# A change to a kernel

A Trainium2 kernel in raw Bass. Each change is traced through the code before it is run; then its result is given, and at the end why.

## The inputs

From the reference program:

~~~python
kernel_name = 'mk_lm_tower_d2_tok_ids768_r4_55d991'
~~~

The reference program's inputs, by name, type and shape:

~~~text
x: int32 [32, 128]
mask_BS_i1_0: int32 [32, 128]
L0_tok_tok_w: float32 [30522, 192]
L0_tok_pos_w: float32 [128, 192]
L0_tok_type_w: float32 [2, 192]
L0_tok_gamma: float32 [192]
L0_tok_beta: float32 [192]
L0_attn_Wq: float32 [192, 192]
L0_attn_Wk: float32 [192, 192]
L0_attn_Wv: float32 [192, 192]
L0_ffn_phi: float32 [64, 16, 192]
L0_ffn_ln_g: float32 [64, 192]
L0_ffn_ln_b: float32 [64, 192]
L0_ffn_w1: float32 [64, 192, 384]
L0_ffn_b1: float32 [64, 384]
L0_ffn_w2: float32 [64, 384, 192]
L0_ffn_b2: float32 [64, 192]
L1_attn_w_qkv: float32 [576, 192]
L1_attn_w_proj: float32 [192, 192]
L1_attn_b_proj: float32 [192]
L1_ffn_router_w: float32 [192, 8]
L1_ffn_w1: float32 [8, 192, 768]
L1_ffn_b1: float32 [8, 768]
L1_ffn_w2: float32 [8, 768, 192]
L1_ffn_b2: float32 [8, 192]
~~~

## The kernel

This version passes the check below. Parts that the changes do not touch are left out, as marked.

~~~python
from contextlib import ExitStack
import concourse.bass as bass
from concourse import mybir
import numpy as np
F32 = mybir.dt.float32
F32R = mybir.dt.float32r
I32 = mybir.dt.int32
ALU = mybir.AluOpType
ACT = mybir.ActivationFunctionType
AX_X = mybir.AxisListType.X
ds = bass.ds
P = 128
NB = 32
D = 192
DR = D - P
# ... lines 16 to 33 left out
def even(ap):
    return group4(ap).rearrange("p (i two) n -> p i two n", two=2)[:, :, 0, :]
def odd(ap):
# ... lines 37 to 46 left out
def turn_blocks(pe, main, rest, rows, ident, turned):
    for j in range(GB):
        last = pe.transpose(main[:, j * P:(j + 1) * P], main_of(rows, j), ident[:])
    last.then_inc(turned, 1)
    for i in range(2):
        last = pe.transpose(rest[:, i * P:(i + 1) * P], rest_of(rows, i), ident[:])
    last.then_inc(turned, 1)
def round_rest(act, stacked, rest):
    two = rest.rearrange("p (i n) -> p i n", i=2)
    act.activation(even(stacked[0:DR]), two[0:DR], ACT.Copy)
    return act.activation(odd(stacked[DR:P]), two[DR:P], ACT.Copy)
def less_rounded(dve, stacked, rest):
    two = rest.rearrange("p (i n) -> p i n", i=2)
    dve.tensor_tensor(even(stacked[DR:P]), two[0:DR], even(stacked[0:DR]).bitcast(F32), ALU.subtract)
    return dve.tensor_tensor(odd(stacked[0:DR]), two[DR:P], odd(stacked[DR:P]).bitcast(F32), ALU.subtract)
def matmuls(pe, out, pairs, **kw):
    for n, (w, m) in enumerate(pairs):
        last = pe.matmul(out, w, m, start=n == 0, stop=n == len(pairs) - 1, **kw)
    return last
def keep_busy(pe, T, out, n):
    for _ in range(n):
        pe.matmul(out, T["spare"][:, 0:P], T["spare"][:], start=True, stop=True)
# ... lines 69 to 90 left out
class Alloc:
# ... lines 92 to 95 left out
    def sem(self, name):
        self.sems.append(self.nc.alloc_semaphore(name))
# ... lines 98 to 101 left out
def tower_program(nc, ins, out):
    with ExitStack() as ctx:
        al = Alloc(nc, ctx)
        T = {}
        T["ident"] = al.sb("ident", [P, P])
        T["h"] = al.sb("h_all", [P, NB, D])
# ... lines 108 to 110 left out
        T["bank"] = ctx.enter_context(nc.psum_tensor("bank", [P, 8, 512], F32))
        T["xs"] = nc.dram_tensor("slot_sums", [NS, NB, 1 + D], F32, kind="Internal").ap()
        T["lg"] = nc.dram_tensor("slot_logits", [NB, P, NC, P], F32, kind="Internal").ap()
        T["nm_rows"] = nc.dram_tensor("token_neg_max_rows", [NB, P], F32, kind="Internal").ap()
        T["nm"] = al.sb("token_neg_max", [P, NB])
        T["ys"] = nc.dram_tensor("slot_outputs", [NS, NB, D], F32, kind="Internal").ap()
# ... lines 117 to 121 left out
        with ExitStack() as c1:
            small = ExpertLoads(Alloc(nc, c1), al, "e0", NE0, H0, T["xs"].rearrange("s b d -> (s b) d"),
                                ins["w1_0"], ins["b1_0"], ins["w2_0"], (ins["ln_g"], ins["ln_b"]))
            with ExitStack() as c2:
# ... lines 126 to 130 left out
                for n, shape in (("M", [P, 2, D]), ("Wv", [P, 2, D]),
                                 ("causal", [P, P]), ("pos0", [P, D]), ("dtype", [P, D]),
                                 ("maskf", [P, NB]), ("gamma", [P, D]), ("beta", [P, D]),
                                 ("phiT0", [P, NS]), ("phiT1", [P, NS])):
                    T[n] = a2.sb(n, shape)
                T["ids"] = a2.sb("ids", [P, NB], I32)
                T["phi_norm"] = a2.sb("phi_norm", [P, 2, SP_E])
                tower_sems = tower_phase(nc, ins, T, small)
            with ExitStack() as c3:
# ... lines 140 to 143 left out
                with ExitStack() as c4:
                    large = ExpertLoads(Alloc(nc, c4), al, "e1", NE1, H1, T["xm"], ins["w1_1"], ins["b1_1"],
                                        ins["w2_1"], slots=early.slots)
                    large.xf, large.xhi, large.xlo, large.xst = small.xf, small.xhi, small.xlo, small.xst
# ... lines 148 to 150 left out
class ExpertLoads:
    def __init__(self, sb_of, sem_of, name, n_exp, hid, rows, w1, b1T, w2, ln=None, slots=None):
        sb = lambda n, *a: sb_of.sb(f"{name}_{n}", *a)
        sem = lambda n: sem_of.sem(f"{name}_{n}")
        self.n_exp, self.hid, self.MT = n_exp, hid, hid // P
        self.src, self.w1, self.b1T, self.w2, self.ln = rows, w1, b1T, w2, ln
        self.w1raw = [sb(f"w1raw{u}", [P, 2, hid]) for u in range(2)]
        self.w2s = [sb(f"w2_{u}", [P, self.MT, D]) for u in range(2)]
        self.b1s = sb("b1", [P, self.MT, n_exp])
# ... lines 160 to 162 left out
        if ln is not None:
            self.sums = [sb(f"slot_sums{u}", [P, 4, 1 + D]) for u in range(2)]
            self.lng, self.lnb = sb("ln_gain", [P, 2, n_exp]), sb("ln_shift", [P, 2, n_exp])
            self.rows_wide = [sb(f"rows{u}", [P, 4, D + DR]) for u in range(2)]
# ... lines 167 to 169 left out
            self.xhi = [sb(f"x_hi{u}", [P, 2, 512], F32R) for u in range(2)]
            self.xlo = [sb(f"x_lo{u}", [P, 512], F32R) for u in range(2)]
            self.xst = [sb(f"x_hi_over_lo{u}", [P, 512], F32R) for u in range(2)]
            self.w1hi, self.w1lo = [[sb(f"w1{part}0", [P, 2, hid], F32R)] for part in ("hi", "lo")]
# ... lines 174 to 180 left out
        else:
            parts = [w[:, 0:2 * hid].bitcast(F32R).rearrange("p (k h) -> p k h", k=2) for w in slots]
            self.w1hi = [sb("w1hi0", [P, 2, hid], F32R), parts[0]]
            self.w1lo = [sb("w1lo0", [P, 2, hid], F32R), parts[1]]
# ... lines 185 to 188 left out
    def load_rows(self, sp, n, u):
        x = self.src[ds(n * 4 * P, 4 * P), :].rearrange("(p j) d -> p j d", j=4)
        sp.dma_start(self.rows[u][:, 0:4:2, :], x[:, 0:4:2, TAG:]).then_inc(self.rows_in[u], 16)
        sp.dma_start(self.rows[u][:, 1:4:2, DR:], x[:, 1:4:2, TAG:TAG + P]).then_inc(self.rows_in[u], 16)
        sp.dma_start(self.rows[u][:, 1:4:2, 0:DR], x[:, 1:4:2, TAG + P:]).then_inc(self.rows_in[u], 16)
    def load_w1(self, sp, n, u):
        w = self.w1[ds(n, 1), :, :].rearrange("a d h -> (a d) h")
        sp.dma_start(self.w1raw[u][:, 0, :], w[0:P]).then_inc(self.w1_in[u], 16)
        sp.dma_start(self.w1raw[u][0:DR, 1, :], w[P:D]).then_inc(self.w1_in[u], 16)
        sp.dma_start(self.w1raw[u][DR:P, 1, :], w[P:D]).then_inc(self.w1_in[u], 16)
    def load_w2(self, sp, n, u):
        sp.dma_start(self.w2s[u][:], self.w2[ds(n, 1), :, :].rearrange("a (k p) d -> p (a k) d", p=P)
                     ).then_inc(self.w2_in[u], 16)
    def load_small(self, sp):
        if self.ln is not None:
            for t, g in ((self.lng, self.ln[0]), (self.lnb, self.ln[1])):
                sp.dma_start(t[:, 0, :], g[0:P]).then_inc(self.small_in, 16)
                sp.dma_start(t[0:DR, 1, :], g[P:D]).then_inc(self.small_in, 16)
                sp.dma_start(t[DR:P, 1, :], g[P:D]).then_inc(self.small_in, 16)
# ... lines 208 to 230 left out
    def first_turn(self, pe, u, banks, ident):
        pe.wait_ge(self.normed, u + 1)
        past(pe, self.x_taken, 2 * u)
        turn_blocks(pe, banks[0], banks[1], self.rows[u], ident, self.turned)
    def first_take(self, act, u, banks):
        if u == 0:
            act.wait_ge(self.small_in, 16 * 7)
        for k, c in enumerate((4 * P, 2 * P)):
# ... lines 239 to 243 left out
        act.activation(self.xhi[u][:, 0, :], self.xf[:, 0, :], ACT.Copy)
        round_rest(act, self.xst[u], self.xf[:, 1, 0:2 * P]).then_inc(self.x_hi_ready, 1)
    def first_w1_hi(self, act):
        act.wait_ge(self.w1_in[0], 48)
        act.activation(self.w1hi[0][:], self.w1raw[0][:], ACT.Copy).then_inc(self.w1_hi_ready, 1)
    def first_split(self, dve):
        dve.wait_ge(self.x_hi_ready, 1)
        dve.tensor_tensor(self.xlo[0][:], self.xf[:, 0, :], self.xhi[0][:, 0, :].bitcast(F32), ALU.subtract)
        less_rounded(dve, self.xst[0], self.xf[:, 1, 0:2 * P]).then_inc(self.x_split, 1)
        dve.wait_ge(self.w1_hi_ready, 1)
        dve.tensor_tensor(self.w1lo[0][:], self.w1raw[0][:], self.w1hi[0][:].bitcast(F32), ALU.subtract
# ... lines 255 to 260 left out
class CombineLoads:
    def __init__(self, sb_of, sem_of, T, ins):
        sb, sem = sb_of.sb, sem_of.sem
        self.T, self.ins = T, ins
# ... lines 265 to 269 left out
        self.rank, self.numbers = sb("rank", [P, NE1]), sb("token_numbers", [P, NB])
# ... lines 271 to 286 left out
    def first_outputs(self, sp, stored):
        for u in range(2):
            sp.wait_ge(stored[u], 16 * (NE0 - NE0 // NC) // 2)
        for b in range(2):
            self.load_outputs(sp, b, slice(0, NC - 1), self.ys_in)
    def last_outputs(self, sp):
        for u in range(2):
            sp.wait_ge(self.stored[u], 16 * NE0 // 2)
        for b in range(2):
            self.load_outputs(sp, b, slice(NC - 1, NC), self.ys_last_in)
    def sync(self, sp, stored):
        ins = self.ins
        self.stored = stored
        for k, rows in ((0, slice(0, P)), (1, slice(0, DR)), (1, slice(DR, P))):
# ... lines 301 to 326 left out
def tower_phase(nc, ins, T, small):
    with ExitStack() as ctx:
        al = Alloc(nc, ctx)
        sb, sem = al.sb, lambda n: al.sem(f"tower_{n}")
        bank, ident, h, half = T["bank"], T["ident"], T["h"], T["half"]
        ids = T["ids"]
        maski, type0, type1 = sb("maski", [P, NB], I32), sb("type0", [P, D]), sb("type1", [P, D])
        WqT0, WqT1 = sb("WqT0", [P, D + DR]), sb("WqT1", [DR, D + DR])
        Mhi, Mlo = sb("M_hi", [P, 2, P], F32R), sb("M_lo", [P, 2, P], F32R)
        M_rest = sb("M_rest_hi_and_lo", [P, 2, 2 * DR], F32R)
        Wvhi, Wvlo = sb("Wv_hi", [P, 2, D], F32R), sb("Wv_lo", [P, 2, D], F32R)
        M_hi_ready, M_split, Wv_hi_ready, Wv_split = sem("M_hi_ready"), sem("M_split"), sem("Wv_hi_ready"), sem("Wv_split")
        WkT0, WkT1 = sb("WkT0", [P, D]), sb("WkT1", [DR, D])
# ... lines 340 to 354 left out
        xThi, xTlo = small.xhi[0], small.xlo[0]
        xTboth, xT_hi_ready, xT_split = small.xst[0], sem("xT_hi_ready"), sem("xT_split")
# ... lines 357 to 362 left out
        v_done, v_took = sem("v_product"), sem("v_took")
# ... lines 364 to 384 left out
        nm_rows = sb("token_max_rows", [NB, P])
# ... lines 386 to 407 left out
        with nc.Block() as block:
            @block.sync
            def _(sp):
# ... lines 411 to 417 left out
                sp.dma_start(T["Wv"][0:DR, 1, :], ins["Wv"][P:D]).then_inc(wv_in, 16)
                sp.dma_start(T["Wv"][DR:P, 1, :], ins["Wv"][P:D]).then_inc(wv_in, 16)
                sp.dma_start(T["phiT0"][:], ins["phiT"][0:P]).then_inc(phi_in, 16)
                sp.dma_start(T["phiT1"][0:DR], ins["phiT"][P:D]).then_inc(phi_in, 16)
                sp.dma_start(T["phiT1"][DR:P], ins["phiT"][P:D]).then_inc(phi_in, 16)
# ... lines 423 to 448 left out
            def _(pool):
# ... lines 450 to 482 left out
                pool.memset(ident[:], 0.0).then_inc(consts, 1)
                pool.memset(T["causal"][:], 0.0).then_inc(consts, 1)
                pool.wait_ge(consts, 4)
                pool.affine_select(out=ident[:], in_=ident[:], compare_op=ALU.not_equal, fill=1.0, base=0,
# ... lines 487 to 493 left out
            def _(dve):
# ... lines 495 to 512 left out
                def embed(e, s):
# ... lines 514 to 518 left out
                    if s == 1:
# ... lines 520 to 522 left out
                        if e == 0:
                            dve.wait_ge(M_hi_ready, 1)
                            dve.tensor_tensor(Mlo[:], T["M"][:, :, 0:P], Mhi[:].bitcast(F32), ALU.subtract)
                            dve.tensor_tensor(M_rest[:, :, DR:], T["M"][:, :, P:D], M_rest[:, :, 0:DR].bitcast(F32),
# ... lines 527 to 550 left out
                def attn(a, s):
                    if s == 0:
                        dve.wait_ge(xT_hi_ready, a + 1)
                        past(dve, v_done, 2 * a)
# ... lines 555 to 573 left out
                def slot_input(x, s):
# ... lines 575 to 577 left out
                    if s == 1:
# ... lines 579 to 581 left out
                        for j in range(GB):
                            places = ((slice(1, 1 + D), slice(0, D)),) if j % 2 == 0 else (
                                (slice(DR, D), slice(0, P)), (slice(0, DR), slice(P, D)))
# ... lines 585 to 668 left out
                dve.memset(T["minus_upper"][0:DR, :], 0.0)
                dve.memset(T["minus_upper"][DR:P, :], -1.0)
# ... lines 671 to 676 left out
                dve.memset(zero[:, :, 1:2], float(NB * P)).then_inc(zeroed, 1)
# ... lines 678 to 684 left out
            def _(act):
# ... lines 686 to 699 left out
                act.activation(M_rest[:, :, 0:DR], T["M"][:, :, P:D], ACT.Copy).then_inc(M_hi_ready, 1)
# ... lines 701 to 705 left out
                def evict(e_before, e, a, x, s):
                    if s == 7 and e is not None:
                        past(act, v_done, 2 * e)
# ... lines 709 to 725 left out
                    if s == 4 and a is not None:
                        past(act, av_done, 2 * a)
                        take(v_done, 2 * a + 1, v[:, 0:2, :], pair(b4), v_took)
                    if s == 5 and a is not None:
                        take(v_done, 2 * a + 2, v[:, 2:4, :], pair(b7), v_took)
                    if s == 6 and a is not None:
                        take(pT_done, a + 1, pT[:], b7, pT_took)
                def exps(n):
                    act.wait_ge(col_max, n + 1)
                    past(act, turned, n - 1)
                    for j in range(GB):
                        js = slice(j * P, (j + 1) * P)
# ... lines 738 to 782 left out
                act.activation(nm_rows[:], b5[0:NB, 0:P], ACT.Copy).then_inc(nm_rows_ready, 1)
            @block.tensor
            def _(pe):
                idle_bank = bank[:, 2, :]
                pe.wait_ge(T["spare_set"], 1)
                keep_busy(pe, T, idle_bank, 14)
# ... lines 789 to 793 left out
                keep_busy(pe, T, idle_bank, 48)
                def turn_x(e, k):
# ... lines 796 to 802 left out
                    for j in range(GB):
                        last = pe.transpose(b5[:, j * P:(j + 1) * P], xn[:, j, k * P:(k + 1) * P], ident[:])
# ... lines 805 to 818 left out
                def scores(a):
                    pe.wait_ge(q_took, 2 * a + 2)
                    for j in range(GB):
                        c = slice(j * P, (j + 1) * P)
                        last = matmuls(pe, b7[:, c], [(qT0[:, c], xT[:, 0, c]), (qT1[:, c], xT[:, 1, c])])
                    last.then_inc(score_done, 1)
                def values(a, k):
# ... lines 826 to 829 left out
                    for j in range(2):
                        js = slice((2 * k + j) * P, (2 * k + j + 1) * P)
# ... lines 832 to 834 left out
                    last.then_inc(v_done, 1)
                def turn_probs(a):
                    pe.wait_ge(v_took, 2 * a + 2)
                    pe.wait_ge(exp_done, a + 1)
                    for j in range(GB):
                        last = pe.transpose(b7[:, j * P:(j + 1) * P], ex[:, j, :], ident[:])
                    last.then_inc(pT_done, 1)
                def attend(a, k):
                    pe.wait_ge(pT_took, a + 1)
                    for j in range(2):
                        js = slice((2 * k + j) * P, (2 * k + j + 1) * P)
# ... lines 846 to 848 left out
                def turn_x3(x, k):
# ... lines 850 to 855 left out
                    for j in range(GB if k == 0 else 2):
                        last = pe.transpose(b5[:, j * P:(j + 1) * P], (main_of, rest_of)[k](x3[x % 3], j, 1), ident[:])
                    last.then_inc(x3T_done, 1)
                def turn_max(f):
                    pe.wait_ge(run_max_ready, (f + 1) * (NC - 1))
                    pe.wait_ge(xT_took, 2 * min(f + 4, NG))
                    for j in range(GB):
                        js = slice(j * P, (j + 1) * P)
                        last = pe.transpose(b5[:, js], run_max[:, f % 2, js], ident[:])
                    last.then_inc(mT_done, 1)
                def logits_of(n):
# ... lines 867 to 873 left out
                    cs = slice(c * P, (c + 1) * P)
# ... lines 875 to 878 left out
                def turn_weights(n):
                    pe.wait_ge(exped, n + 1)
                    past(pe, disp_ready, n)
                    for j in range(GB):
                        js = slice(j * P, (j + 1) * P)
                        last = pe.transpose(b1[:, js], ls[:, n % 2, js], ident[:])
# ... lines 885 to 892 left out
                def slot(t, s, e, a, x, n0, n1, n2, f):
                    if (a == 0 and s != 1) or (a == 1 and s in (0, 2, 4)):
                        keep_busy(pe, T, idle_bank, 6 if (s, a) in ((0, 0), (5, 0), (0, 1)) else 3)
# ... lines 896 to 921 left out
                    if t == LAST and s in (6, 7):
                        small.first_turn(pe, s - 6, (b4, b7), ident)
                    if t == LAST and s == 6:
                        keep_busy(pe, T, b5, 6)
                each_slot(slot)
                keep_busy(pe, T, bank[:, 6, :], 4)
                pe.wait_ge(nm_ready, NG)
                pe.transpose(b5[0:NB, 0:P], T["nm"][:], ident[:]).then_inc(nm_turned, 1)
                keep_busy(pe, T, bank[:, 6, :], 4)
        return al
def past(eng, sem, value, wait=None):
    if not isinstance(value, int) or value > 0:
        if wait:
            wait(eng, sem, value)
        else:
            eng.wait_ge(sem, value)
def expert_phase(nc, T, name, L, dst, b2, act_fn, sem_of, routed_to=None, then=None):
    n_exp, hid, MT, src, ln = L.n_exp, L.hid, L.MT, L.src, L.ln
    turns = n_exp // 2
    routed = routed_to is not None
    halves = 2 if routed else 1
    with ExitStack() as ctx:
        sb = lambda n, *a: Alloc(nc, ctx).sb(f"{name}_{n}", *a)
        sem = lambda n: sem_of.sem(f"{name}_{n}")
        bank, ident = T["bank"], T["ident"]
# ... lines 947 to 952 left out
        w1raw, w2s, b1s = L.w1raw, L.w2s, L.b1s
        if routed:
            w1hi, w1lo = L.w1hi, L.w1lo
        else:
            w1hi = [L.w1hi[0], sb("w1hi1", [P, 2, hid], F32R)]
            w1lo = [L.w1lo[0], sb("w1lo1", [P, 2, hid], F32R)]
        b2s = [sb(f"b2_{u}", [P, D]) for u in range(2)]
        stage = [sb(f"stage{u}", [P, 4, D]) for u in range(2)]
        ysum = [sb(f"ysum{u}", [P, 4, D]) for u in range(2)] if routed else stage
        xf, xhi, xlo, xst = L.xf, L.xhi, L.xlo, L.xst
        if routed:
# ... lines 964 to 966 left out
        hf, loaded = sb("h_full", [P, MT, 512]), sb("table_loaded", [P, 1])
# ... lines 968 to 971 left out
        w1_done, w2_done = sem("w1_product"), sem("w2_product")
        acted, y_added = sem("acted"), sem("y_added")
        if routed:
# ... lines 975 to 979 left out
        def hbank(u, m):
            return bank[:, 2 + (u * MT + m) % 2, :]
        def in_quarters(n):
            return routed and isinstance(n, int) and n == n_exp - 1
        def quarter(j):
            return bank[:, 4 + j, 0:D]
        def ybank(u):
            return bank[:, 4 + 2 * u:6 + 2 * u, 0:2 * D]
# ... lines 988 to 993 left out
        with nc.Block() as block:
            @block.sync
            def _(sp):
# ... lines 997 to 1006 left out
                def load_w2(n, u):
                    past(sp, w2_done, halves * (n - 1))
                    L.load_w2(sp, n, u)
                def turn(i):
                    for u in range(2):
                        n = i * 2 + u
                        if ln is not None and (not isinstance(n, int) or n + 4 < n_exp):
                            load_rows(n + 4, u)
                        if not isinstance(n, int) or n + 3 < n_exp:
                            load_w1(n + 3, 1 - u)
                        if ln is None and (not isinstance(n, int) or n + 4 < n_exp):
                            load_rows(n + 4, u)
                        if not isinstance(n, int) or n + 2 < n_exp:
# ... lines 1020 to 1023 left out
                if not routed:
# ... lines 1025 to 1030 left out
                if routed:
# ... lines 1032 to 1046 left out
            if routed:
                @block.gpsimd
                def _(pool):
                    def turn(i):
                        for u in range(2):
                            n = i * 2 + u
                            for j in range(4):
# ... lines 1054 to 1057 left out
                                pool.indirect_dma_start(
                                    out=routed_to,
                                    out_offset=bass.IndirectOffsetOnAxis(ap=numbers[u][:, j, :], axis=0),
                                    in_=ysum[u][:, j, :], in_offset=None, bounds_check=NB * P - 1,
                                    oob_is_err=False, compute_op=ALU.add).then_inc(stored[u], 16)
                    each_pair(pool, turn)
            @block.tensor
            def _(pe):
                def turn_rows(n, u):
                    if ln is not None:
                        pe.wait_ge(normed, n + 1)
                    else:
                        pe.wait_ge(rows_in[u], 48 * (n // 2 + 1) if isinstance(n, int) else (n - u) * 24 + 48)
                    past(pe, x_taken, 2 * n)
                    turn_blocks(pe, bank[:, 0, :], bank[:, 1, :], rows[u], ident, turned)
                def turn(i):
                    for u in range(2):
                        n = i * 2 + u
                        pe.wait_ge(x_split, n + 1)
                        pe.wait_ge(w1_split, n + 1)
                        for m in range(MT):
                            past(pe, acted, n * MT + m - 1)
                            ms = slice(m * P, (m + 1) * P)
                            matmuls(pe, hbank(u, m), [
                                (w1hi[u][:, 0, ms], xhi[u][:, 0, :]), (w1lo[u][:, 0, ms], xhi[u][:, 0, :]),
                                (w1hi[u][:, 0, ms], xlo[u][:]), (w1hi[u][:, 1, ms], xst[u][:]),
                                (w1lo[u][:, 1, ms], xst[u][:])]).then_inc(w1_done, 1)
                        rows_last = not routed and isinstance(n, int) and n == 0
                        if not rows_last and (not isinstance(n, int) or n + 2 < n_exp):
                            turn_rows(n + 2, u)
                        pe.wait_ge(w2_in[u], 16 * (i + 1))
                        past(pe, y_added, halves * (n if in_quarters(n) else n - 1))
                        for j in range(4):
                            js = slice(j * P, (j + 1) * P)
                            y = quarter(j) if in_quarters(n) else ybank(u)[:, j // 2, (j % 2) * D:(j % 2 + 1) * D]
                            for k in range(MT):
                                if j == 0:
                                    pe.wait_ge(acted, n * MT + k + 1)
                                last = pe.matmul(y, hf[:, k, js], w2s[u][:, k, :], start=k == 0, stop=k == MT - 1)
                            if in_quarters(n) or (j + 1) % (4 // halves) == 0:
                                last.then_inc(w2_done, 1)
                        if rows_last:
                            turn_rows(n + 2, u)
                if routed:
                    idle_bank = bank[:, 7, :]
                    keep_busy(pe, T, idle_bank, 4)
                    turn_rows(0, 0)
                    keep_busy(pe, T, idle_bank, 4)
                    turn_rows(1, 1)
                each_pair(pe, turn)
                if not routed:
                    keep_busy(pe, T, hbank(0, 0), 8)
            @block.scalar
            def _(act):
# ... lines 1112 to 1118 left out
                def w1_hi(n, u, i):
                    act.wait_ge(w1_in[u], 48 * (i + 1))
                    past(act, w1_done, (n - 1) * MT)
                    act.activation(w1hi[u][:], w1raw[u][:], ACT.Copy).then_inc(w1_hi_ready, 1)
                def take_x(n, u):
                    for k, c in enumerate((4 * P, 2 * P)):
# ... lines 1125 to 1133 left out
                    past(act, w1_done, (n - 1) * MT)
                    act.activation(xhi[u][:, 0, :], xf[:, 0, :], ACT.Copy)
                    round_rest(act, xst[u], xf[:, 1, 0:2 * P]).then_inc(x_hi_ready, 1)
                def send(n, u):
                    if routed:
                        past(act, gated, 2 * (n - 1))
                        parts = 4 if in_quarters(n) else 2
                        for k in range(parts):
                            js = slice(k * 4 // parts, (k + 1) * 4 // parts)
# ... lines 1143 to 1148 left out
                def turn(i):
                    for u in range(2):
                        n = i * 2 + u
                        if not isinstance(n, int) or (2 if routed else 1) <= n + 1 < n_exp:
# ... lines 1153 to 1156 left out
                        for m in range(MT):
                            act.wait_ge(w1_done, n * MT + m + 1)
                            act.activation(hf[:, m, :], hbank(u, m), act_fn,
                                           bias=b1s[:, m, ds(n, 1)]).then_inc(acted, 1)
                            if m == (1 if routed else MT - 1) and not in_quarters(n) and (
                                    not isinstance(n, int) or n > 0):
                                send(n - 1, 1 - u)
                        if routed and not in_quarters(n):
                            load_tags(n, u)
                        if not isinstance(n, int) or n + 1 < n_exp:
                            load_b2(n + 1, 1 - u)
                        if not isinstance(n, int) or n + 2 < n_exp:
# ... lines 1169 to 1171 left out
                if routed:
# ... lines 1173 to 1178 left out
                send(n_exp - 1, 1)
            @block.vector
            def _(dve):
                def split_x(n, u):
                    dve.wait_ge(x_hi_ready, n + 1)
                    dve.tensor_tensor(xlo[u][:], xf[:, 0, :], f32(xhi[u][:, 0, :]), ALU.subtract)
                    less_rounded(dve, xst[u], xf[:, 1, 0:2 * P]).then_inc(x_split, 1)
                def w1_lo(n, u):
                    dve.wait_ge(w1_hi_ready, n + 1)
                    dve.tensor_tensor(w1lo[u][:], w1raw[u][:], f32(w1hi[u][:]), ALU.subtract).then_inc(w1_split, 1)
                def slot_stats(n, u):
                    wait_apart(dve, rows_in[u], 16 * (n // 2 + 1) if isinstance(n, int) else (n - u) * 8 + 16)
# ... lines 1191 to 1208 left out
                def turn(i):
                    for u in range(2):
                        n = i * 2 + u
                        if not isinstance(n, int) or n + 1 < n_exp:
                            split_x(n + 1, 1 - u)
                        if not isinstance(n, int) or (2 if routed else 1) <= n + 1 < n_exp:
                            w1_lo(n + 1, 1 - u)
                        if ln is not None and isinstance(n, int) and n == 0:
                            slot_stats(2, 0)
                            slot_norm(2, 0)
                        if ln is not None and (not isinstance(n, int) or n + 3 < n_exp):
                            slot_stats(n + 3, 1 - u)
                            slot_norm(n + 3, 1 - u)
                        if routed and (not isinstance(n, int) or n > 0):
                            gate(n - 1, 1 - u, i - 1 + u)
                        if then is not None and isinstance(n, int) and n == n_exp - 1:
                            then.vector(dve)
                        dve.wait_ge(b2_in[u], 16 * (i + 1))
                        past(dve, stored[u], (64 if routed else 16) * i)
                        y_out = ysum[u][:].rearrange("p (a c) d -> p a c d", a=2)
                        y_in = ybank(u).rearrange("p a (c d) -> p a c d", c=2)
                        if in_quarters(n):
                            dve.wait_ge(tags_in[u], 16 * (i + 1))
                            dve.tensor_copy(numbers[u][:], tags[u][:, :, 1:2])
                            for j in range(4):
                                dve.wait_ge(w2_done, 2 * n + j + 1)
# ... lines 1235 to 1240 left out
                        for k in range(halves):
                            part = slice(k * (2 // halves), (k + 1) * (2 // halves))
                            dve.wait_ge(w2_done, halves * n + k + 1)
                            dve.tensor_tensor(y_out[:, part], y_in[:, part], b2s[u][:].unsqueeze(1).unsqueeze(1)
                                              .broadcast_to([P, 2 // halves, 2, D]), ALU.add).then_inc(y_added, 1)
                def gate(n, u, i):
                    dve.wait_ge(tags_in[u], 16 * (i + 1))
                    dve.tensor_copy(numbers[u][:], tags[u][:, :, 1:2])
                    for k in range(2):
                        js = slice(2 * k, 2 * k + 2)
# ... lines 1251 to 1253 left out
                if routed:
                    split_x(0, 0)
                each_pair(dve, turn)
def combine_phase(nc, ins, T, out, early, large, sem_of):
    with ExitStack() as ctx:
        al = Alloc(nc, ctx)
        sb, sem = al.sb, sem_of.sem
        bank, ident, h, half = T["bank"], T["ident"], T["h"], T["half"]
# ... lines 1262 to 1267 left out
        x4 = sb("x4", [P, D + DR])
# ... lines 1269 to 1277 left out
        esum, einv = sb("head_exp_sum", [P, 4, 3]), sb("head_inv", [P, 4, 3])
        einv_wide, oT = sb("head_inv_wide", [P, 2, P]), sb("oT", [P, 2 * P])
# ... lines 1280 to 1295 left out
        scattered = [sem(f"scattered{k}") for k in range(3)]
        S = {n: sem(n) for n in (
            "values_padded", "padded", "pool_tables", "router_cleared", "Y_done",
            "h2_ready", "ln4_var", "ln4_rstd", "ln5_var", "ln5_rstd", "x4_ready", "x4T_done", "x4_hi_ready", "x4_split",
            "qk_done", "v_done", "v_took", "rope_ready", "qkT_done", "qk_took",
            "S_done", "head_max", "S_exp", "pT_done", "pT_took", "o_ready", "einv_ready", "head_out_done", "einvT_done", "einvT_took",
            "p_done", "h3_ready", "x5_ready", "x5T_done", "x5T_took", "router_done", "logits_read",
            "router_exped", "chosen", "counted", "counts_read", "placed", "numbered")}
        S.update(ones_set=early.ones_set, W_split=early.W_split, C_ready=early.C_ready, C_exp=early.C_exp)
        head_out, head_inv = bank[:, 1, 0:2 * P], bank[:, 2, 0:2 * P]
        x4T = bank[:, 0, 2 * P:4 * P]
        projected = bank[:, 1, 0:D]
        router_out = bank[:, 7, 0:2 * P].rearrange("p (j e) -> p j e", e=P)[:, :, 0:NE1]
        counts_out = bank[:, 7, 0:2 * NE1].rearrange("p (j e) -> p j e", e=NE1)
        NPAIR = NB // 2
        def each_turn(turn):
            def batch(b):
                return b if 0 <= b < NB else None
            def pair(first_turn, t):
                k, odd = divmod(t - first_turn, 2)
                return k if odd == 0 and 0 <= k < NPAIR else None
            for t in range(NB + 6):
                turn(t, t % 2, batch(t + 1), batch(t), batch(t - 1), batch(t - 2), batch(t - 3),
                     pair(5, t), pair(6, t), pair(7, t))
        def bank7_free(eng, a, r, z):
            eng.wait_ge(S["S_exp"], 4 * (NB if a is None else a + 1))
            past(eng, S["counts_read"], r if r is not None else z)
            past(eng, S["logits_read"], r if r is not None else z + 1)
        with nc.Block() as block:
            @block.sync
            def _(sp):
# ... lines 1327 to 1329 left out
                def load_outputs(b):
                    past(sp, S["Y_done"], b - 1)
                    early.load_outputs(sp, b, slice(0, NC), ys_in)
                early.last_outputs(sp)
                def turn(t, u, n, y, q, a, p, r, z, w):
                    if 2 <= t + 1 < NB:
                        load_outputs(t + 1)
                    if t + 2 < NB:
                        load_logits(t + 2)
                    if t == NB - 4:
                        large.load_first_weights(sp)
                    if 0 <= t - 4 < NB:
# ... lines 1342 to 1347 left out
                sp.wait_ge(out_stored, 16 * NB)
# ... lines 1349 to 1382 left out
                each_turn(turn)
            @block.tensor
            def _(pe):
                def heads_of(o, c, done):
                    matmuls(pe, o, [
                        (x4hi[:, 0:P], Whi[:, 0, c]), (x4hi[:, 0:P], Wlo[:, 0, c]), (x4lo[:], Whi[:, 0, c]),
                        (x4both[:], Whi[:, 1, c]), (x4both[:], Wlo[:, 1, c])]).then_inc(S[done], 1)
                def turn(t, u, n, y, q, a, p, r, z, w):
                    if t >= NB + 2:
                        keep_busy(pe, T, bank[:, 3, :], 6)
                    if y is not None:
                        if y == 0:
                            keep_busy(pe, T, bank[:, 6, :], 2)
                            pe.wait_ge(S["ones_set"], 2)
                        pe.wait_ge(ys_in[u], 16 * (y // 2 + 1))
                        pe.wait_ge(S["C_exp"], y + 1)
                        past(pe, S["h2_ready"], y)
                        past(pe, S["x4_split"], y)
                        for c in range(NC):
                            if y < 2 and c == NC - 1:
                                pe.wait_ge(early.ys_last_in[u], 16)
                            last = pe.matmul(bank[:, 0, 0:D + 1], cT[:, c, :], ysb[u][:, c, :],
                                             start=c == 0, stop=c == NC - 1)
                        last.then_inc(S["Y_done"], 1)
                    if q is not None:
                        if q == 0:
                            pe.wait_ge(S["W_split"], 1)
                        pe.wait_ge(S["x4_split"], q + 1)
                        past(pe, S["qk_took"], q)
                        past(pe, S["einvT_took"], q - 1)
                        heads_of(bank[:, 2, 0:2 * D], slice(0, 2 * D), "qk_done")
                    if p is not None:
                        if p == 0:
                            pe.wait_ge(tables_in, 48)
                        pe.wait_ge(S["o_ready"], p + 1)
                        matmuls(pe, projected, [(oT[:, g * P:(g + 1) * P], Wp[:, g, :]) for g in range(2)]
                                ).then_inc(S["p_done"], 1)
                    if r is not None:
                        bank7_free(pe, a, r, z)
                        pe.wait_ge(S["x5_ready"], 2 * r + 2)
                        for j in range(2):
                            for k in range(2):
                                last = pe.transpose(bank[:, 7, (2 * j + k) * P:(2 * j + k + 1) * P],
                                                    x5[r % 3][:, j, TAG + k * DR:TAG + k * DR + P], ident[:])
# ... lines 1427 to 1434 left out
                    if a is not None:
                        pe.wait_ge(S["S_exp"], 4 * a + 4)
                        for k in range(3):
                            for m in range(4):
                                s, g = divmod(k * 4 + m, 3)
                                last = pe.transpose(bank[:, 4 + k, m * P:(m + 1) * P], pr[:, s, g, :], ident[:])
                            last.then_inc(S["pT_done"], 1)
                    if q is not None:
                        pe.wait_ge(S["rope_ready"], q + 1)
                        past(pe, S["h3_ready"], q - 1)
                        for k in (1, 0):
                            for g in range(3):
                                last = pe.transpose(
                                    bank[:, 2 - k, g * P:(g + 1) * P],
                                    qk[:, k * NH + 4 * g:k * NH + 4 * g + 4, :].rearrange("p a d -> p (a d)"),
                                    ident[:])
# ... lines 1451 to 1459 left out
                    if t < 2:
                        keep_busy(pe, T, bank[:, 6, :], 10)
                    if y is not None:
                        pe.wait_ge(S["x4_ready"], y + 1)
                        for k in range(2):
                            last = pe.transpose(x4T[:, k * P:(k + 1) * P], x4[:, k * P:(k + 1) * P], ident[:])
                        last.then_inc(S["x4T_done"], 1)
                    if q is not None:
                        past(pe, S["v_took"], q)
                        heads_of(bank[:, 3, 0:D], slice(2 * D, 3 * D), "v_done")
                        pe.wait_ge(S["qk_took"], q + 1)
                        if a is not None:
                            pe.wait_ge(S["pT_took"], 3 * a + 3)
                        if r is not None:
                            pe.wait_ge(S["logits_read"], r + 1)
                        if z is not None:
                            pe.wait_ge(S["counts_read"], z + 1)
                        for g in range(3):
                            gs = slice(g * P, (g + 1) * P)
                            for s in range(4):
                                rows = slice(32 * s, 32 * s + HD)
                                last = pe.matmul(bank[:, 4 + s, gs], kqT[rows, 1, gs], kqT[rows, 0, gs],
                                                 start=True, stop=True)
                                if g == 2:
                                    last.then_inc(S["S_done"], 1)
                    if a is not None:
                        past(pe, S["qk_took"], min(t, NB))
                        pe.wait_ge(S["einv_ready"], a + 1)
                        for g in range(2):
                            last = pe.transpose(bank[:, 2, g * P:(g + 1) * P], einv_wide[:, g, :], ident[:])
                        last.then_inc(S["einvT_done"], 1)
                        pe.wait_ge(S["pT_took"], 3 * a + 3)
                        pe.wait_ge(S["v_took"], a + 1)
                        past(pe, S["h3_ready"], t - 2)
                        if t > NB:
                            keep_busy(pe, T, bank[:, 3, :], 4)
                        for first, step, rows, start, stop in ((0, 2, 0, True, False), (1, 2, 0, False, True),
                                                               (8, 1, 1, True, True)):
                            for k in range(4):
                                head = first + step * k
                                last = pe.matmul(bank[32 * k:32 * k + 32, 1, rows * P:(rows + 1) * P], vs[u][:, head, :],
                                                 pT[:, head % 4, head // 4, :], start=start, stop=stop)
                        last.then_inc(S["head_out_done"], 1)
                each_turn(turn)
                keep_busy(pe, T, bank[:, 3, :], 20)
            @block.scalar
            def _(act):
                def large_w1_hi(k):
                    act.wait_ge(large.w1_in[k], 48)
                    act.activation(large.w1hi[k][:], large.w1raw[k][:], ACT.Copy).then_inc(large.w1_hi_ready, 1)
                def exp_combine(b):
                    act.wait_ge(S["C_ready"], b + 1)
                    past(act, S["Y_done"], b)
                    act.activation(cT[:], lg[b % 2][:], ACT.Exp).then_inc(S["C_exp"], 1)
                def turn(t, u, n, y, q, a, p, r, z, w):
                    if a is not None:
                        for s in range(4):
                            act.wait_ge(S["head_max"], 2 * a + s // 2 + 1)
                            past(act, S["einv_ready"], a)
# ... lines 1519 to 1530 left out
                    if t == NB:
# ... lines 1532 to 1541 left out
                        act.activation(kqT[:], bank[:, 1:3, 0:3 * P], ACT.Copy).then_inc(S["qk_took"], 1)
                    if t == NB:
                        large_w1_hi(1)
                    if y is not None:
                        act.wait_ge(S["x4T_done"], y + 1)
                        past(act, S["v_done"], y)
                        act.activation(x4hi[:], x4T, ACT.Copy).then_inc(S["x4_hi_ready"], 1)
                    if n is not None:
                        exp_combine(n)
                    if a is not None:
                        act.wait_ge(S["einvT_done"], a + 1)
                        past(act, S["o_ready"], a)
                        act.activation(einvT[:], head_inv, ACT.Copy).then_inc(S["einvT_took"], 1)
                    if q is not None:
                        if q == 0:
                            act.wait_ge(S["values_padded"], 4)
                        act.wait_ge(S["v_done"], q + 1)
                        past(act, S["head_out_done"], q - 1)
                        by_halves = vs[1 - u][:].rearrange("p (i b) (e d) -> p i (b e) d", b=2, e=2)
                        act.activation(by_halves[:, :, 0:4:3, :],
                                       bank[:, 3, 0:D].rearrange("p (i b d) -> p i b d", b=2, d=HD), ACT.Copy).then_inc(S["v_took"], 1)
                act.wait_ge(S["router_cleared"], 1)
                act.dma_start(rw0[:, 0:NE1], ins["router"][0:P]).then_inc(router_in, 16)
                act.dma_start(rw1[DR:P, 0:NE1], ins["router"][P:D]).then_inc(router_in, 16)
# ... lines 1566 to 1570 left out
            def _(dve):
# ... lines 1572 to 1589 left out
                def large_w1_lo(k):
                    dve.wait_ge(large.w1_hi_ready, k + 1)
                    dve.tensor_tensor(large.w1lo[k][:], large.w1raw[k][:], large.w1hi[k][:].bitcast(F32),
                                      ALU.subtract).then_inc(large.w1_split, 1)
                def widen():
                    dve.tensor_copy(einv_wide[:, 0, :].rearrange("p (g s d) -> p g s d", g=2, s=4),
                                    einv[:, :, 0:2].rearrange("p s g -> p g s").unsqueeze(3)
                                    .broadcast_to([P, 2, 4, HD]))
                    dve.tensor_copy(einv_wide[:, 1, :].rearrange("p (s d) -> p s d", s=4),
                                    einv[:, :, 2:3].broadcast_to([P, 4, 2 * HD])).then_inc(S["einv_ready"], 1)
                def turn(t, u, n, y, q, a, p, r, z, w):
# ... lines 1601 to 1628 left out
                    if p is not None:
                        dve.wait_ge(S["head_out_done"], p + 1)
                        past(dve, S["p_done"], p)
                        dve.wait_ge(S["einvT_took"], p + 1)
                        dve.tensor_tensor(oT[:], head_out, einvT[:], ALU.mult).then_inc(S["o_ready"], 1)
# ... lines 1634 to 1707 left out
                    if a is not None:
                        past(dve, S["einvT_done"], a)
# ... lines 1710 to 1714 left out
                    if t == NB + 1:
# ... lines 1716 to 1720 left out
                    if y is not None:
                        dve.wait_ge(S["x4_hi_ready"], y + 1)
                        past(dve, S["v_done"], y)
# ... lines 1724 to 1731 left out
                    if t == NB:
# ... lines 1733 to 1740 left out
def host_layout(inputs):
    a = {k: np.asarray(v) for k, v in inputs.items()}
    return {
# ... lines 1744 to 1751 left out
        "numbers": np.ascontiguousarray(np.arange(NB * P, dtype=np.float32).reshape(NB, P).T),
# ... lines 1753 to 1774 left out
def kernel(**inputs):
# ... lines 1776 to 1781 left out
    out = nc.dram_tensor("out", (NB, P, D), F32, kind="ExternalOutput").ap()
# ... lines 1783 to 1785 left out
~~~

## The check

Each version is built for the chip and then run in the instruction-level simulator with its race detector on. The run must end, and the outputs must be finite and agree with the reference within bounds. A version can fail by a data race, a semaphore race, a deadlock, NaN or inf, wrong values, a read of memory that it has not written, or a refusal by the build. The simulator fills memory that was never written with NaN and refuses most reads of bytes that still belong to an earlier tile.

## Change 1, to the kernel above

~~~diff
--- before.py
+++ after.py
@@ -1070,24 +1070,61 @@
                         pe.wait_ge(rows_in[u], 48 * (n // 2 + 1) if isinstance(n, int) else (n - u) * 24 + 48)
                     past(pe, x_taken, 2 * n)
                     turn_blocks(pe, bank[:, 0, :], bank[:, 1, :], rows[u], ident, turned)
+                def first_passes(u, m, whole):
+                    ms = slice(m * P, (m + 1) * P)
+                    passes = [(w1hi[u][:, 0, ms], xhi[u][:, 0, :]), (w1lo[u][:, 0, ms], xhi[u][:, 0, :]),
+                              (w1hi[u][:, 0, ms], xlo[u][:]), (w1hi[u][:, 1, ms], xst[u][:])]
+                    if whole:
+                        passes.append((w1lo[u][:, 1, ms], xst[u][:]))
+                    for n, (w, x) in enumerate(passes):
+                        last = pe.matmul(hbank(u, m), w, x, start=n == 0, stop=whole and n == 4)
+                    return last
+                def rest_pass(u, m, blocks, at):
+                    ms = slice(m * P, (m + 1) * P)
+                    return pe.matmul(blocks(hbank(u, m)), w1lo[u][at, 1, ms], blocks(xst[u][at]), start=False, stop=True)
+                def second_pass(u, j, k):
+                    y = ybank(u)[:, j // 2, (j % 2) * D:(j % 2 + 1) * D]
+                    return pe.matmul(y, hf[:, k, j * P:(j + 1) * P], w2s[u][:, k, :], start=k == 0, stop=k == MT - 1)
                 def turn(i):
                     for u in range(2):
                         n = i * 2 + u
                         pe.wait_ge(x_split, n + 1)
                         pe.wait_ge(w1_split, n + 1)
-                        for m in range(MT):
-                            past(pe, acted, n * MT + m - 1)
-                            ms = slice(m * P, (m + 1) * P)
-                            matmuls(pe, hbank(u, m), [
-                                (w1hi[u][:, 0, ms], xhi[u][:, 0, :]), (w1lo[u][:, 0, ms], xhi[u][:, 0, :]),
-                                (w1hi[u][:, 0, ms], xlo[u][:]), (w1hi[u][:, 1, ms], xst[u][:]),
-                                (w1lo[u][:, 1, ms], xst[u][:])]).then_inc(w1_done, 1)
                         rows_last = not routed and isinstance(n, int) and n == 0
-                        if not rows_last and (not isinstance(n, int) or n + 2 < n_exp):
-                            turn_rows(n + 2, u)
+                        next_rows = not rows_last and (not isinstance(n, int) or n + 2 < n_exp)
+                        if routed:
+                            for m in range(MT):
+                                past(pe, acted, n * MT + m - 1)
+                                first_passes(u, m, True).then_inc(w1_done, 1)
+                            if next_rows:
+                                turn_rows(n + 2, u)
+                        else:
+                            for m in range(2):
+                                past(pe, acted, n * MT + m - 1)
+                                first_passes(u, m, False)
+                            rest_pass(u, 0, even, slice(0, DR))
+                            rest_pass(u, 1, odd, slice(DR, P))
+                            rest_pass(u, 0, odd, slice(DR, P)).then_inc(w1_done, 1)
+                            rest_pass(u, 1, even, slice(0, DR)).then_inc(w1_done, 1)
+                            if next_rows:
+                                turn_rows(n + 2, u)
+                            past(pe, acted, n * MT + 1)
+                            first_passes(u, 2, True).then_inc(w1_done, 1)
                         pe.wait_ge(w2_in[u], 16 * (i + 1))
                         past(pe, y_added, halves * (n if in_quarters(n) else n - 1))
-                        for j in range(4):
+                        if not routed:
+                            for k in range(2):
+                                pe.wait_ge(acted, n * MT + k + 1)
+                                for j in (0, 2):
+                                    second_pass(u, j, k)
+                            pe.wait_ge(acted, n * MT + 3)
+                            for j in (0, 2):
+                                second_pass(u, j, 2)
+                            for j in (1, 3):
+                                for k in range(MT):
+                                    last = second_pass(u, j, k)
+                            last.then_inc(w2_done, 1)
+                        for j in range(4 if routed else 0):
                             js = slice(j * P, (j + 1) * P)
                             y = quarter(j) if in_quarters(n) else ybank(u)[:, j // 2, (j % 2) * D:(j % 2 + 1) * D]
                             for k in range(MT):
~~~

### Trace

1. Hunks in order.
   - New `first_passes(u, m, whole)`: four or five matmuls into `hbank(u, m)` (PSUM bank 2 or 3).
   - New `rest_pass`: a K=64 matmul of `w1lo[u][at, 1, ms]` with half of the columns of `xst[u][at]`, into the same columns of `hbank`.
   - New `second_pass(u, j, k)`: one matmul into `ybank(u)`, banks 4 to 7.
   - `turn`, routed side: the m loop uses `first_passes(u, m, True)`, then `turn_rows`.
   - `turn`, unrouted side: m=0 and m=1 take four passes each, then four `rest_pass` calls, `turn_rows`, and m=2 last. `w1_done`, `acted`, `x_taken` and `normed` are touched.
   - Second product, unrouted side: order becomes j=0,2 by k, then j=1,3, with one `w2_done` increment. The old loop runs zero times there.

2. Routed side. The five pairs are those of the removed list in the same order. With `whole` true, start is at n=0 and stop at n=4. `past(pe, acted, n * MT + m - 1)` stays before each m and `.then_inc(w1_done, 1)` after it. The inner `n` is local to `first_passes`, so the turn's `n` is untouched. The second product runs `range(4)` as before. Nothing changes on the chip here.

3. What is MT on the unrouted side? `H0` is left out. The new code names m=0, 1, 2 and `acted` n*MT+3, so it fits MT=3 only. No printed line contradicts three. The rest is traced with MT=3.

4. Values of the dropped half. In `round_rest`, even blocks of `xst` hold the high part in partitions 0:64 and odd blocks hold it in 64:128. `less_rounded` puts the low parts in the opposite halves. `load_w1` writes the same 64 weight rows to `[0:DR, 1]` and `[DR:P, 1]`. The old full pass gave w1lo·(hi+lo). The new pairs, `even` with `slice(0, DR)` and `odd` with `slice(DR, P)`, give w1lo·hi. The missing w1lo·xlo is a product of two rounding residues, second order and far below the retained terms. Does each m receive both parities? m=0 gets even (first call) and odd (third). m=1 gets odd (second) and even (fourth). All 512 columns are covered once.

5. Accumulation bits. The first of the four passes has start=True over the whole 512-column bank, so all column bits are set. Each `rest_pass` has start=False and adds. No other start falls in that bank before them: m=0 and m=1 sit in different banks (2,3 for u=0; 3,2 for u=1). Stop is reached once for each column before ScalarE reads it.

6. Legality. `xst[u][at]` is [64,512], and `even` or `odd` of it is [64,2,128]. The output view is [128,2,128] and the weights are [64,128]. Both inputs start at partition 0 or both at 64, both are F32R, and N is 256. The views on a 64-partition slice are already built in `round_rest`. Start partitions 0 and 64 are legal row positions.

7. Row tiles in one bank. The Trainium skill's PSUM page says two TensorE writes from different row tiles may not access one bank × quadrant at the same time. With A for m=0's bank and B for m=1's, the sequence is: tile 0→A, tile 64→B, tile 64→A, tile 0→B.
   - First and second may overlap, in different banks.
   - Third needs the rows that second uses, so it follows second's stream. First started no later than second and has equal length (256 columns). The Trainium skill's TensorE page says matmuls start and end in program order, so first ends no later than second.
   - Fourth starts no earlier than third, hence after second has streamed. It may overlap third, but that writes A.
   - The full-row passes before, and the full-row transposes after, share rows with every tile.
   The interleaving therefore keeps same-bank writes of different tiles apart. How strictly the race detector treats such a pair is not printed, and some risk remains.

8. `w1_done`. Increments in turn n: third `rest_pass` gives 3n+1, fourth 3n+2, m=2 gives 3n+3. ScalarE waits `n * MT + m + 1` for m. At 3n+1, the earlier even pass of m=0 has completed too, since completion is in program order. While ScalarE reads A, the fourth pass writes B, a different bank.

9. Bank reuse. For n=0: m=0 waits for nothing, and m=1 waits for 0, skipped. m=2 returns to bank 2 and waits acted ≥1. For n=1: m=0 in bank 3 waits acted ≥2 (n=0's m=1), m=1 in bank 2 waits ≥3, m=2 in bank 3 waits ≥4. General n is the same shift, so every reuse has its read ordered.

10. `turn_rows` now precedes m=2. Can that close a cycle? At n=0 `rows_last` keeps it at the end of the turn. At n=1 it needs normed ≥4 and x_taken ≥6.
    - Slot 3 is normalised in VectorE's turn 0, after `slot_norm(2, 0)` and before that turn's y add.
    - Slot 2 is taken at the end of ScalarE's turn 0, after PE's turn 0 transposed it.
    At a middle n, slot n+2 is normalised in VectorE's turn n-1. Its queue predecessors there are `split_x(n)` and `w1_lo(n)`, fed by ScalarE before its acted of turn n. The taking of n+1 is at the end of ScalarE's turn n-1. Neither needs the m=2 product of turn n. The body of `slot_norm` is left out. At n=n_exp-2 and later `next_rows` is false.

11. Operand overwrites. `take_x(n+2)` waits w1_done (n+1)*3, which is the increment after m=2, so `xhi`, `xlo` and `xst` are no longer read. `w1_hi(n+1)` waits n*3, the end of turn n-1, and `w1_lo` follows it through `w1_hi_ready`. The earlier rest passes shorten no protection.

12. Second product. `acted` waits n*3+1, n*3+2 and n*3+3 precede k=0, 1, 2. j=0 uses the first bank's columns 0:192 and j=2 the second bank's, so two open groups are in different banks. Groups j=1 and j=3 start after j=0 and j=2 have stopped. Their start clears bits, not data, and nothing adds to those columns again. `w2_in` and `past(pe, y_added, n - 1)` stand before all of them. The single `w2_done` matches halves=1, where VectorE waits n+1. Could ScalarE overwrite `hf` too early? Its write for n+1 waits w1_done 3(n+1)+1, which PE raises after all second passes of n.

13. Weighing. No certain fault follows. The riskiest new access is the pair of row tiles 0 and 64 into one bank, closed by the call order `rest_pass(u, 0, even, ...)`, `rest_pass(u, 1, odd, ...)`, `rest_pass(u, 0, odd, ...)`, `rest_pass(u, 1, even, ...)`. Behind it stand the unseen MT=3 and the unseen body of `slot_norm`. The forecast is a pass, with a reported race as the main alternative.

Verdict before the run: it passes the check (chance of passing: 79 in 100).

### Result

The version failed with a data race.

~~~text
PsumBankConflict: PSUM bank conflict (core 0): PE WRITE(bank) and the earlier PE WRITE(bank) both use PSUM bank 2, partitions 0-31, and nothing orders them: the earlier instruction is PE instruction #1469 and engine PE is only synchronized with PE instructions through #1460. PSUM collision: two Tensor Engine matmuls from different row tiles (stationary operands at SBUF partitions 0 and 64, tiling mode 64x128) write the same PSUM bank quadrant (partitions 0-127 and 0-127) without ordering. The PE array runs different row tiles of one tiling mode concurrently; on trn2 this is NRT error 1004 (PSUM_COLLISION) at 4 or more fp32 columns per matmul and silently wrong sums at 1-2 columns.
Prior Instruction I-5123 :  PE Matmult out=[dt.float32@bank_set+1024:[[4096, 128], [256, 2], [1, 128]]] in=[dt.float32r@e0_x_hi_over_lo0_set:[[512, 64], [256, 2], [1, 128]], dt.float32r@e0_w1lo0_set+384:[[768, 64], [1, 128]]] start_tensor_calc=False stop_tensor_calc=True tile_size=(64, 128) tile_position=(0, 0) 
Current Instruction I-5125 :  PE Matmult out=[dt.float32@bank_set+1152:[[4096, 128], [256, 2], [1, 128]]] in=[dt.float32r@e0_x_hi_over_lo0_set+32896:[[512, 64], [256, 2], [1, 128]], dt.float32r@e0_w1lo0_set+49536:[[768, 64], [1, 128]]] start_tensor_calc=False stop_tensor_calc=True tile_size=(64, 128) tile_position=(64, 0)  update:S[e0_w1_product]++1
~~~

## Trying a fix

Step 7 of the trace found this pair. I-5123 is the first `rest_pass`, `tile_position=(0, 0)`, into bank 2 at offset 1024; I-5125 is the third, `(64, 0)`, at 1152. PE is synchronized only through #1460, short of #1469, so call order gives none. A repair needs a completion wait before the tiles swap banks.

~~~diff
--- before.py
+++ after.py
@@ -971,4 +971,5 @@
         act_steps = sem("act_steps")
         w1_done, w2_done = sem("w1_product"), sem("w2_product")
+        rest_done = None if routed else sem("rest_passes")
         acted, y_added = sem("acted"), sem("y_added")
         if routed:
@@ -1103,6 +1104,7 @@
                                 past(pe, acted, n * MT + m - 1)
                                 first_passes(u, m, False)
-                            rest_pass(u, 0, even, slice(0, DR))
-                            rest_pass(u, 1, odd, slice(DR, P))
+                            rest_pass(u, 0, even, slice(0, DR)).then_inc(rest_done, 1)
+                            rest_pass(u, 1, odd, slice(DR, P)).then_inc(rest_done, 1)
+                            pe.wait_ge(rest_done, 2 * n + 2)
                             rest_pass(u, 0, odd, slice(DR, P)).then_inc(w1_done, 1)
                             rest_pass(u, 1, even, slice(0, DR)).then_inc(w1_done, 1)
~~~

The wait for `2 * n + 2` counts both increments of every turn so far, so the third and fourth calls start after the first two have written; the fourth's pair in the other bank is closed too. Both producers precede the wait on the same queue, so no cycle arises. One more semaphore is allocated, and the left-out allocation limit and `each_pair` carry some risk, as does any fault the race hid. A pass is likely. Chance of passing: 87 in 100.

The patched version stopped with an error in the simulator.

~~~text
RuntimeError: I-5126: start=False matmul into bank outside an open accumulation group in that PSUM bank (none started, already stopped, or the data belongs to another group): missing start=True?
~~~

### A second try, on top of the first

The first fault is gone: the race no longer shows, and the first try's wait stays. It had hidden a second fault. `first_passes(u, m, False)` opens one group over the bank and leaves it open, but `rest_pass` sets `stop=True` on every call. The even call closes m=0's group in bank 2, though its odd columns still lack their pass; the later odd call has `start=False` and finds the group "already stopped". The numbers fit: the third call was I-5125, and the inserted wait likely makes it I-5126. The message speaks of the group "in that PSUM bank", so a stop per half of the columns, as step 5 assumed, is not accepted. The fourth call has the same slip in the other bank. A repair can set stop only on each bank's last pass, with `start=False` kept so that the partial sum survives.

~~~diff
--- before.py
+++ after.py
@@ -1081,7 +1081,7 @@
                         last = pe.matmul(hbank(u, m), w, x, start=n == 0, stop=whole and n == 4)
                     return last
-                def rest_pass(u, m, blocks, at):
+                def rest_pass(u, m, blocks, at, final):
                     ms = slice(m * P, (m + 1) * P)
-                    return pe.matmul(blocks(hbank(u, m)), w1lo[u][at, 1, ms], blocks(xst[u][at]), start=False, stop=True)
+                    return pe.matmul(blocks(hbank(u, m)), w1lo[u][at, 1, ms], blocks(xst[u][at]), start=False, stop=final)
                 def second_pass(u, j, k):
                     y = ybank(u)[:, j // 2, (j % 2) * D:(j % 2 + 1) * D]
@@ -1104,9 +1104,9 @@
                                 past(pe, acted, n * MT + m - 1)
                                 first_passes(u, m, False)
-                            rest_pass(u, 0, even, slice(0, DR)).then_inc(rest_done, 1)
-                            rest_pass(u, 1, odd, slice(DR, P)).then_inc(rest_done, 1)
+                            rest_pass(u, 0, even, slice(0, DR), False).then_inc(rest_done, 1)
+                            rest_pass(u, 1, odd, slice(DR, P), False).then_inc(rest_done, 1)
                             pe.wait_ge(rest_done, 2 * n + 2)
-                            rest_pass(u, 0, odd, slice(DR, P)).then_inc(w1_done, 1)
-                            rest_pass(u, 1, even, slice(0, DR)).then_inc(w1_done, 1)
+                            rest_pass(u, 0, odd, slice(DR, P), True).then_inc(w1_done, 1)
+                            rest_pass(u, 1, even, slice(0, DR), True).then_inc(w1_done, 1)
                             if next_rows:
                                 turn_rows(n + 2, u)
~~~

Each bank now has one start and one stop, the stop on its last write, and `w1_done` still rises on that write, so ScalarE reads a closed group. The second product keeps one open group per bank. The remaining risk is a simulator that wants a stop on the other half's columns too, or a later fault still hidden, such as the moved `turn_rows` or the dropped product. A pass is likely. Chance of passing: 85 in 100.

The patched version passed the check.

The pass confirms both patches together: the wait orders the row tiles, and one stop ends each split group; no chip ran it. The first try's "A repair needs a completion wait before the tiles swap banks" is too strong: one full-height pass, as before the change, would also do. The cure keeps the split, but the third call now waits for the second's completion too.

## Why change 1 failed

The deciding rule is in the message and on the Trainium skill's PSUM page: different row tiles of one tiling mode may not write one bank × quadrant at the same time, disjoint columns included, and software must synchronize them. The checker credits neither queue order nor the matmul between. Before the change one full-height pass, `(w1lo[u][:, 1, ms], xst[u][:])`, stood here, with no row tiles.

The second fault has its own rule, shown by the simulator's refusal: for matmuls called as here and writing all 128 partitions, `start=False` needs a group still open in their PSUM bank, and a stop on part of the columns closes it. Before the change `stop=n == len(pairs) - 1` gave one stop, on the last pass. On trn2 the PSUM page gives the stop flag no observable effect, so this refusal shows no wrong sum on the chip.

Chip harm from the race is unclear. Overlapping writes of this kind raise error 1004 at this width, but the run does not show whether the matmul between, on the same rows as the later write, would keep the two apart on a chip.

The trace in hindsight. Step 7 went wrong. It quoted the right rule and then closed the pair with "The interleaving therefore keeps same-bank writes of different tiles apart". It took start and end order, plus one matmul on the same rows, for the synchronization that the rule demands. Even on its own terms the argument is short. It shows that the third call follows the second's streaming, not its end. The TensorE page says that one matmul's drain overlaps the next one's fill, so the first call's last writes were never shown to precede the third's first.

Step 5 missed the second fault. "Stop is reached once for each column" counts stops by column, while for these matmuls, which write all 128 partitions, the simulator keeps the group by bank. `stop=True` in `rest_pass`, called twice for one `hbank`, was there to see. In the patched version the flag is false on the first call for each bank.

Step 13 named the row-tile pair as the riskiest, but called it closed by call order. Step 3's MT=3 is borne out: a `w1lo` row of 768 elements means hid=384. The counts of steps 8, 9, 11 and 12 hold.

To carry over. When a full-height matmul is split into passes on different row tiles, such as SBUF partitions 0 to 63 and 64 to 127, check every pair of row tiles that writes one PSUM bank and quadrant, even in disjoint columns. Neither queue order nor a matmul issued between them on the later write's rows counts as synchronization for this checker. Check too that the stop flag stands only on the last pass of the group in that bank.
